# A change to a kernel

A Trainium2 kernel in raw Bass. Each change is traced through the code before it is run; then its result is given, and at the end why.

## The reference

~~~python
import numpy as np
import jax
import jax.numpy as jnp
def _softmax(x, axis=-1):
    return jax.nn.softmax(x, axis=axis)
def _gelu(x):
    return jax.nn.gelu(x, approximate=True)
def _silu(x):
    return jax.nn.silu(x)
def _sigmoid(x):
    return jax.nn.sigmoid(x)
def _layernorm(x, axis=-1, eps=1e-05):
    m = jnp.mean(x, axis=axis, keepdims=True)
    v = jnp.var(x, axis=axis, keepdims=True)
    return (x - m) / jnp.sqrt(v + eps)
def _scatter_add(tgt, idx, src, axis=0):
    return tgt.at[idx].add(src)
def _segment_sum(src, seg, n):
    return jax.ops.segment_sum(src, seg, n)
kernel_name = 'mk_seq_preln_d1_jaxref_r4_d5dede'
def setup_inputs(seed: int=0):
    np.random.seed(seed)
    _w = jnp.asarray
    def _L0_attn_setup():
        import math
        import jax, jax.numpy as jnp
        import numpy as np
        D_MODEL = 256
        N_HEADS = 16
        HEAD_DIM = D_MODEL // N_HEADS
        B, L = (1, 1024)
        def _slopes(n_heads):
            ratio = 2.0 ** (-8.0 / n_heads)
            return jnp.asarray([ratio ** (i + 1) for i in range(n_heads)], dtype=jnp.float32)
        key = jax.random.key(seed)
        ks = jax.random.split(key, 5)
        scale = 1.0 / math.sqrt(D_MODEL)
        return {'x': jax.random.normal(ks[0], (B, L, D_MODEL), dtype=jnp.float32), 'q_w': jax.random.normal(ks[1], (D_MODEL, D_MODEL), dtype=jnp.float32) * scale, 'k_w': jax.random.normal(ks[2], (D_MODEL, D_MODEL), dtype=jnp.float32) * scale, 'v_w': jax.random.normal(ks[3], (D_MODEL, D_MODEL), dtype=jnp.float32) * scale, 'o_w': jax.random.normal(ks[4], (D_MODEL, D_MODEL), dtype=jnp.float32) * scale}
    _L0_attn_in = _L0_attn_setup()
    def _L0_ffn_setup():
        import jax, jax.numpy as jnp
        import numpy as np
        B, S, D, F, E = (8, 256, 256, 1024, 8)
        EPS = 1e-05
        key = jax.random.key(seed)
        ks = jax.random.split(key, 4)
        s = 0.02
        return {'input_features': jax.random.normal(ks[0], (B, S, D), jnp.float32), 'centroids': jax.random.normal(ks[1], (E, D), jnp.float32) * 0.1, 'ln_g': jnp.ones((E, D), jnp.float32), 'ln_b': jnp.zeros((E, D), jnp.float32), 'w1': jax.random.normal(ks[2], (E, D, F), jnp.float32) * s, 'b1': jnp.zeros((E, F), jnp.float32), 'w2': jax.random.normal(ks[3], (E, F, D), jnp.float32) * s, 'b2': jnp.zeros((E, D), jnp.float32)}
    _L0_ffn_in = _L0_ffn_setup()
    _d = {'L0_attn_x': _L0_attn_in['x'], 'L0_attn_q_w': _L0_attn_in['q_w'], 'L0_attn_k_w': _L0_attn_in['k_w'], 'L0_attn_v_w': _L0_attn_in['v_w'], 'L0_attn_o_w': _L0_attn_in['o_w'], 'L0_ffn_centroids': _L0_ffn_in['centroids'], 'L0_ffn_ln_g': _L0_ffn_in['ln_g'], 'L0_ffn_ln_b': _L0_ffn_in['ln_b'], 'L0_ffn_w1': _L0_ffn_in['w1'], 'L0_ffn_b1': _L0_ffn_in['b1'], 'L0_ffn_w2': _L0_ffn_in['w2'], 'L0_ffn_b2': _L0_ffn_in['b2']}
    _x0 = _d['L0_attn_x']
    _d['L0_attn_x'] = jax.random.normal(jax.random.fold_in(jax.random.key(seed), 1), (4, 1024, 256), dtype=_x0.dtype)
    del _x0
    return _d
def reference(L0_attn_x, L0_attn_q_w, L0_attn_k_w, L0_attn_v_w, L0_attn_o_w, L0_ffn_centroids, L0_ffn_ln_g, L0_ffn_ln_b, L0_ffn_w1, L0_ffn_b1, L0_ffn_w2, L0_ffn_b2):
    def _L0_attn_ref(x, q_w, k_w, v_w, o_w):
        import math
        import jax, jax.numpy as jnp
        import numpy as np
        D_MODEL = 256
        N_HEADS = 16
        HEAD_DIM = D_MODEL // N_HEADS
        B, L = (1, 1024)
        def _slopes(n_heads):
            ratio = 2.0 ** (-8.0 / n_heads)
            return jnp.asarray([ratio ** (i + 1) for i in range(n_heads)], dtype=jnp.float32)
        b, l, _ = x.shape
        def proj(w):
            return (x @ w).reshape(b, l, N_HEADS, HEAD_DIM).transpose(0, 2, 1, 3)
        q, k, v = (proj(q_w), proj(k_w), proj(v_w))
        scale = math.sqrt(HEAD_DIM)
        scores = jnp.einsum('bhid,bhjd->bhij', q, k) / scale
        pos = jnp.arange(l)
        distance = jnp.abs(pos[None, :] - pos[:, None]).astype(jnp.float32)
        alibi = -distance[None, :, :] * _slopes(N_HEADS)[:, None, None]
        scores = scores + alibi[None]
        causal = pos[None, :] <= pos[:, None]
        scores = jnp.where(causal[None, None], scores, -jnp.inf)
        attn = jax.nn.softmax(scores, axis=-1)
        out = jnp.einsum('bhij,bhjd->bhid', attn, v)
        out = out.transpose(0, 2, 1, 3).reshape(b, l, D_MODEL)
        return out @ o_w
    def _L0_ffn_ref(input_features, centroids, ln_g, ln_b, w1, b1, w2, b2):
        import jax, jax.numpy as jnp
        import numpy as np
        B, S, D, F, E = (8, 256, 256, 1024, 8)
        EPS = 1e-05
        x = input_features.reshape(-1, D)
        aff = jax.lax.stop_gradient(x @ centroids.T)
        eid = jnp.argmax(aff, axis=-1)
        alpha = jax.nn.sigmoid(jnp.sum(x * centroids[eid], axis=-1, keepdims=True))
        mu = jnp.mean(x, axis=-1, keepdims=True)
        var = jnp.mean((x - mu) ** 2, axis=-1, keepdims=True)
        xn = (x - mu) * jax.lax.rsqrt(var + EPS)
        xln = xn * ln_g[eid] + ln_b[eid]
        onehot = jax.nn.one_hot(eid, E, dtype=x.dtype)
        ffn = jnp.zeros_like(x)
        for e in range(E):
            h = jax.nn.relu(xln @ w1[e] + b1[e])
            ffn = ffn + onehot[:, e:e + 1] * (h @ w2[e] + b2[e])
        out = x + alpha * ffn
        return out.reshape(input_features.shape)
    x = L0_attn_x
    x = x + _L0_attn_ref(_layernorm(x, axis=-1), L0_attn_q_w, L0_attn_k_w, L0_attn_v_w, L0_attn_o_w)
    x = x + _L0_ffn_ref(_layernorm(x, axis=-1), L0_ffn_centroids, L0_ffn_ln_g, L0_ffn_ln_b, L0_ffn_w1, L0_ffn_b1, L0_ffn_w2, L0_ffn_b2)
    return x
_drawn_inputs = setup_inputs
def setup_inputs(seed=0):
    import zlib
    import numpy as np
    out = dict(_drawn_inputs(seed))
    spreads = {'L0_ffn_ln_g': (1.0, 0.6),
     'L0_ffn_ln_b': (0.0, 0.8),
     'L0_ffn_b1': (0.0, 0.41),
     'L0_ffn_b2': (0.0, 0.1)}
    factors = {}
    for name, (base, spread) in spreads.items():
        noise = np.random.default_rng([zlib.crc32(name.encode()), seed]).standard_normal(out[name].shape)
        drawn = base * np.exp(spread * noise) if base else spread * noise
        out[name] = jnp.asarray(drawn.astype(out[name].dtype))
    for name, factor in factors.items():
        out[name] = (out[name] * factor).astype(out[name].dtype)
    return out
~~~

## The kernel

This version passes the check below. Parts that the changes do not touch are left out, as marked.

~~~python
from contextlib import ExitStack
import concourse.bass as bass
from concourse import mybir
P = 128
B, L, D = 4, 1024, 256
H, HD = 16, 16
G = 4
HG = H // G
NG = B * G
KT = L // P
HALF = L // 2
F, E = 1024, 8
DC, FC = D // P, F // P
# ... lines 14 to 16 left out
TC = HALF // P
# ... lines 18 to 25 left out
UNROLL = 3
KS, KE = 99, 102
QPART = (0, 0, 0, 1, 1, 2)
# ... lines 29 to 33 left out
STEPS = [(0, k) for k in range(4)] + [(1, k) for k in range(8)]
NS = len(STEPS)
CHUNKS = [(3, 0), (1, 0), (2, 0), (0, 0),
          (6, 1), (5, 1), (7, 0), (7, 1), (6, 0), (5, 0), (4, 0), (4, 1)]
def first_col(s):
    half, kt = STEPS[s]
    return max(kt * P - half * HALF, 0)
# ... lines 41 to 56 stand in the diff
    ctx = ExitStack()
    def sb(name, shape, dt):
        return ctx.enter_context(nc.sbuf_tensor(name, shape, dt))
    def sem(name):
        return ctx.enter_context(nc.semaphore(name))
    with ctx:
        qk_dram = nc.dram_tensor("qk_parts", [2, 3, B * D, L], BF16).ap()
# ... lines 64 to 66 left out
        identB = sb("identB", [P, P], BF16)
        beforeB = sb("beforeB", [P, P], BF16)
        laterB = sb("laterB", [P, P], BF16)
        onesB = sb("onesB", [P, P], BF16)
        maskF = sb("maskF", [P, HALF], F32)
# ... lines 72 to 82 left out
        mparts = sb("mparts", [P, 3, HG * TC], BF16)
        mrows = sb("mrows", [3 * HG * TC, 2, P], BF16)
# ... lines 85 to 104 left out
        def carve(at, shape, dt=F32):
# ... lines 106 to 108 left out
            cols = n if dt == F32 else n // 2
# ... lines 110 to 119 left out
        q_aug, k_aug, v_grp, probs = [], [], [], []
# ... lines 121 to 136 left out
        o_sb, p1 = carve(p1, [2, HALF])
        rec, p1 = carve(p1, [TC, HG])
# ... lines 139 to 157 left out
        ps = ctx.enter_context(nc.psum_tensor("ps", [P, 8, HALF], F32))
# ... lines 159 to 162 left out
        fill = sem("fill")
# ... lines 164 to 180 left out
        aug_in = [sem(f"aug_in{u}") for u in range(UNROLL)]
        vg_s = sem("vg_s")
        s_ready = sem("s_ready")
        max_s = sem("max_s")
        comb_s = sem("comb_s")
        mneg_s = sem("mneg_s")
        mparts_s = sem("mparts_s")
        mt_ready = sem("mt_ready")
        mt_sb = sem("mt_sb")
# ... lines 190 to 195 stand in the diff
        rec_s = sem("rec_s")
        ao_s = sem("ao_s")
        xr_in = [sem(f"xr_in{f}") for f in range(2)]
        w1_in, w2_in = sem("w1_in"), sem("w2_in")
# ... lines 200 to 239 left out
        AUG_DMAS = 2 * len(QPART) + 1
        def after(eng, s, value):
            if not (isinstance(value, int) and value <= 0):
                eng.wait_ge(s, value)
        def wait_apart(eng, s, value):
            after(eng, s, value)
            if not isinstance(value, int):
                eng.sem_inc(apart, 1)
        def chunks_of(eng, body):
            body(0, 0, False)
            body(0, 1, False)
            with eng.Fori(1, B - 1) as b:
                body(b, 0, False)
# ... lines 253 to 264 stand in the diff
                body(u, u, 0)
            with eng.Fori(1, TILES // UNROLL - 1) as it:
                for u in range(UNROLL):
                    body(it * UNROLL + u, u, it)
            for u in range(UNROLL):
                body(TILES - UNROLL + u, u, TILES // UNROLL - 1)
        block = ctx.enter_context(nc.Block())
        @block.sync
        def _(sp):
            def load_x(b, f):
                src = x_rows[bass.ds(b * L + f * HALF, HALF), :].rearrange("(t p) d -> p t d", p=P)
# ... lines 276 to 278 left out
            for i, w in enumerate((wq, wk, wv)):
                sp.dma_start(wqkv[:, i], w.rearrange("(c p) n -> p c n", p=P)).then_inc(weights_in, 16)
            load_x(0, 1)
            for at, t in ((0, b1), (E * FC, ln_g), (E * (FC + DC), ln_b), (E * (FC + 2 * DC), cent)):
                rows = t.rearrange("e (c p) -> (e c) p", p=P)
                sp.dma_start(tabs[at:at + rows.shape[0], :], rows).then_inc(weights_in, 16)
            sp.dma_start(wos[:, :, :], wo.rearrange("(c p) n -> p c n", p=P)).then_inc(const_in, 16)
            sp.dma_start(identB[:, :], identh).then_inc(const_in, 16)
            sp.dma_start(beforeB[:, :], before).then_inc(const_in, 16)
            sp.dma_start(laterB[:, :], later).then_inc(const_in, 16)
# ... lines 289 to 292 left out
            sp.dma_start(b2r[:, :], b2row.broadcast_to([P, E * D])).then_inc(const_in, 16)
            for u in range(UNROLL):
                sp.dma_start(q_aug[u][96:KS], ones.rearrange("r (f h t) -> r f h t", f=2, h=HG)).then_inc(const_in, 16)
                sp.dma_start(k_aug[u][KS:KE], ones.rearrange("r (h t) -> r h t", h=HG)).then_inc(const_in, 16)
            sp.wait_ge(fill, 1)
            sp.dma_start(list_dram.rearrange("(p c) o -> p (c o)", p=P), no_tok[:, :]).then_inc(lists_clear, 16)
            def load_group(n, u):
                for r, (a, c) in enumerate(zip(QPART, KPART)):
                    rows = slice(16 * r, 16 * r + 16)
                    q_src = qk_dram[0, a, bass.ds(n * 64, 64), :]
                    sp.dma_start(q_aug[u][rows], q_src.rearrange("(h d) (f t) -> d f h t", h=HG, f=2)
                                 ).then_inc(aug_in[u], 16)
                    k_src = qk_dram[1, c, bass.ds(n * 64, 64), :]
                    sp.dma_start(k_aug[u][rows], k_src.rearrange("(h d) t -> d h t", h=HG)
                                 ).then_inc(aug_in[u], 16)
                sp.dma_start(k_aug[u][96:99], alibi[bass.ds(n * 3, 3)]).then_inc(aug_in[u], 16)
            def chunk(b, f, last):
                if not (isinstance(b, int) and b == B - 1):
                    sp.wait_ge(xn_s, 2 * b + f + 1)
                    load_x(b + 1, f)
                for i in range(4):
                    sp.wait_ge(part3_s, 8 * b + 4 * f + i + 1)
                    dst = qk_dram[i // 2, :, bass.ds(b * D + (i % 2) * P, P), f * HALF:(f + 1) * HALF]
                    sp.dma_start(dst.rearrange("a p t -> p a t"),
                                 parts[:, f, i].rearrange("p (a t) -> p a t", a=3)).then_inc(parts_out[f], 16)
                if isinstance(b, int) and (b, f) == (0, 1):
# ... lines 319 to 321 left out
            chunks_of(sp, chunk)
            load_group(1, 1)
            for f in range(2):
                sp.wait_ge(parts_out[f], 64 * B)
            def put_maxima(n, u, half):
                sp.wait_ge(mt_sb, 2 * n + half + 1)
# ... lines 328 to 342 stand in the diff
                             ).then_inc(xr_in[f], 16)
            def load_w1(e):
                sp.dma_start(w1s[:, e].rearrange("p (c f) -> p c f", c=DC),
                             w1[e].rearrange("(c p) f -> p c f", p=P)).then_inc(w1_in, 16)
# ... lines 347 to 350 left out
            sp.wait_ge(ot_ready, 2 * NG)
            load_w1(0)
            for j in range(CH + 1):
                if j < CH:
                    sp.wait_ge(x1_s, 2 * j + 2)
                if j + 2 < CH:
                    src = x_rows[(j + 2) * HALF:(j + 3) * HALF, :].rearrange("(t p) d -> p t d", p=P)
# ... lines 358 to 361 left out
                elif j < CH // 2:
# ... lines 363 to 389 left out
            def load_ids(k, dst, s):
                first = sp.value_load(tile_tab[0:1, 1, bass.ds(k, 1)], min_val=0, max_val=LISTS - P)
                sp.dma_start(dst[:, :], list_dram[bass.ds(first, P), :]).then_inc(s, 16)
# ... lines 393 to 399 left out
            def tile(k, u, it):
                after(sp, out_s[u], 16 * it)
                load_ids(k, ids_s[u], ids_in[u])
                if not (isinstance(k, int) and k + UNROLL >= TILES):
                    sp.wait_ge(gat_in[u], 16 * it + 16)
# ... lines 405 to 409 left out
        def _(pool):
            pool.memset(neg_half[:, :], -0.5)
            pool.memset(no_tok[:, :], NO_TOKEN).then_inc(fill, 1)
# ... lines 413 to 417 left out
            last.then_inc(fill, 1)
# ... lines 419 to 424 left out
            def chunk(b, f, last):
                if not last:
                    inv_std(1 - f, 2 * b + f + 2, stats, var_s, rstd_s)
                for i in range(4):
                    k = 8 * b + 4 * f + i + 1
                    pool.wait_ge(part2_s, k)
                    pool.tensor_tensor(parts[:, f, i, 2 * HALF:], resid[:, i % 2], parts[:, f, i, HALF:2 * HALF],
                                       ALU.subtract).then_inc(part3_s, 1)
            chunks_of(pool, chunk)
            def maxima_parts(n, half):
                k = 2 * n + half
                src = mx[:, 3 * half].rearrange("p h t -> p (h t)")
                v = nm[:, 0]
                r = nm[:, 1]
                if half == 0:
# ... lines 440 to 473 stand in the diff
                for t in range(TC):
                    pool.indirect_dma_start(
                        out=list_dram, out_offset=bass.IndirectOffsetOnAxis(ap=slot[:, f, t:t + 1], axis=0),
# ... lines 477 to 497 left out
            def gather(u, rounds):
                wait_apart(pool, idg_in[u], 16 * rounds)
# ... lines 500 to 507 left out
            def tile(k, u, it):
# ... lines 509 to 511 left out
                wait_apart(pool, ids_in[u], 16 * it + 16)
# ... lines 513 to 518 left out
        def _(act):
            def copy_xt(k, f):
                for c in range(DC):
                    act.wait_ge(xt_ready, 2 * k + c - 1)
                    act.copy(xnT[:, f, c], ps[:, c, :]).then_inc(xt_sb, 1)
            copy_xt(1, 0)
            act.wait_ge(tab_ready, 1)
            act.copy(tabT[:, :], ps[:, 6, 0:TABS]).then_inc(tab_sb, 1)
            def chunk(b, f, last):
                for i in range(4):
                    act.wait_ge(qk_ready, 8 * b + 4 * f + i + 1)
                    after(act, parts_out[f], 64 * b)
                    act.activation(parts[:, f, i, 0:HALF], ps[:, 2 + i, :], ACT.Copy,
                                   scale=HD ** -0.5 if i < 2 else 1.0).then_inc(part1_s, 1)
                if not last:
                    copy_xt(2 * b + f + 2, 1 - f)
                for w in range(2):
                    act.wait_ge(v_ready, 4 * b + 2 * f + w + 1)
                    dst = va[:, bass.ds(b * G * KT * 64, G * KT * 64)].rearrange("p (g k c) -> p k g c", g=G, k=KT)
                    k0 = 4 * f + 2 * w
                    for k in range(2):
                        last_copy = act.copy(dst[:, k0 + k],
                                             ps[:, 6 + w, k * D:(k + 1) * D].rearrange("p (g c) -> p g c", g=G))
                    last_copy.then_inc(v_sb, 1)
            chunks_of(act, chunk)
# ... lines 544 to 574 stand in the diff
                if j >= 2:
                    act.wait_ge(at_ready, j - 1)
                for t in range(TC):
                    last = act.copy(stage[:, f, t].rearrange("p (g c) -> p g c", g=G), ao_v[:, j // 2, 4 * f + t])
                last.then_inc(stage_s, 1)
            def copy_at(j):
                act.wait_ge(at_ready, j + 1)
                for c in range(DC):
                    last = act.copy(aoT[:, j % 2, c], ps[:, c, :])
                last.then_inc(at_sb, 1)
            def copy_yt(j):
                act.wait_ge(yt_ready, j + 1)
                for c in range(DC):
                    last = act.copy(yT[:, j % 2, c], ps[:, 4 + c, :])
                last.then_inc(yt_sb, 1)
            act.wait_ge(ao_s, 2 * NG)
# ... lines 591 to 602 left out
            def hidden(k):
                act.wait_ge(h_ready, 2 * k + 1)
                act.copy(hs[:, 0:HALF], ps[:, 1, :]).then_inc(h_act, 1)
            def tile(k, u, it):
                e = expert_of(k)
                act.wait_ge(gat_in[u], 16 * it + 16)
# ... lines 609 to 618 left out
        @block.vector
        def _(dve):
# ... lines 621 to 628 left out
            def normalise(dst, src, f, k, s_rstd, s_out):
                dve.wait_ge(s_rstd, k)
                for t in range(TC):
                    last = dve.tensor_scalar(dst(t), src[:, f, t], mv[:, f, t, 0:1], rstd[:, f, t:t + 1],
# ... lines 633 to 637 left out
                normalise(lambda t: xn[:, f, t], x_in, f, k, rstd_s, xn_s)
            layer_norm(0, 0, 1)
            def maximum(n, s, h):
# ... lines 641 to 650 stand in the diff
                    dve.tensor_tensor_reduce(src, src, maskF[:, HALF - w:], 1.0, LOW,
# ... lines 652 to 667 stand in the diff
                    after(dve, mparts_s, 2 * n - 1)
                if s == 4:
                    after(dve, mparts_s, 2 * n)
                for h in range(HG):
                    maximum(n, s, h)
                    if out is not None and h == 0:
                        sum_reciprocals(*out)
                    if out is not None and h == 1:
                        attention_out(*out)
                if s == NS - 1:
                    dve.wait_ge(max_s, 48 * n + 48)
                    dve.tensor_tensor(mx[:, 3], mx[:, 1], mx[:, 2], ALU.max).then_inc(comb_s, 1)
            def chunk(b, f, last):
                if not last:
                    layer_norm(b + f, 1 - f, 2 * b + f + 2)
                for i in range(4):
                    k = 8 * b + 4 * f + i + 1
                    p1 = parts[:, f, i, 0:HALF]
                    if last:
                        for c in range(DC):
                            maximum(0, i // 2, (2 * i + c) % HG)
                    dve.wait_ge(part1_s, k)
                    after(dve, part3_s, k - 2)
                    dve.scalar_tensor_tensor(out=resid[:, i % 2], in0=ps[:, 2 + i, :],
                                             scalar=HD ** -0.5 if i < 2 else 1.0, in1=p1,
                                             op0=ALU.mult, op1=ALU.subtract).then_inc(resid_s, 1)
                    dve.wait_ge(resid_s, k)
                    dve.tensor_copy(parts[:, f, i, HALF:2 * HALF], resid[:, i % 2]).then_inc(part2_s, 1)
            chunks_of(dve, chunk)
            for s in range(2, NS):
                step_maxima(0, s)
# ... lines 699 to 729 stand in the diff
            def link(ins):
                links[0] += 1
                ins.then_inc(dve_chain, 1)
# ... lines 733 to 833 left out
            def hidden(k):
                dve.wait_ge(h_ready, 2 * k + 2)
                dve.tensor_copy(hs[:, HALF:], ps[:, 2, :]).then_inc(h_dve, 1)
            def tile(k, u, it):
# ... lines 838 to 851 left out
                dve.reciprocal(alph[:, u, 2:3], alph[:, u, 1:2]).then_inc(y_chain, 1)
                dve.wait_ge(ye_ready, k + 1)
                after(dve, out_s[u], 16 * it)
# ... lines 855 to 863 left out
        @block.tensor
        def _(pe):
            def transpose(dst, src, rows=P):
                return pe.transpose(dst, src, identF[0:rows, 0:rows])
# ... lines 868 to 871 left out
                    for t in range(TC):
                        last = transpose(ps[:, c, t * P:(t + 1) * P], xn[:, f, t, c * P:(c + 1) * P])
                    last.then_inc(xt_ready, 1)
# ... lines 875 to 885 stand in the diff
                          start=True, stop=True).then_inc(s_ready, 1)
            def chunk(b, f, last):
                k = 2 * b + f + 1
                pe.wait_ge(xt_sb, 2 * k)
                for i in range(4):
                    m = (i % 2) * P
                    after(pe, resid_s, 8 * b + 4 * f + i - 3)
                    for c in range(DC):
                        mm = pe.matmul(ps[:, 2 + i, :], wqkv[:, i // 2, c, m:m + P],
                                       xnT[:, f, c], start=(c == 0), stop=(c == DC - 1))
                        if c == DC - 1:
                            mm.then_inc(qk_ready, 1)
                        if last:
                            if i == c == 0:
                                pe.wait_ge(const_in, 16 * CONSTS)
                                pe.wait_ge(aug_in[0], 16 * AUG_DMAS)
                            score_chunk(0, 0, i // 2, (2 * i + c) % HG)
                if not last:
                    turn(k + 1, 1 - f)
                for w in range(2):
                    after(pe, v_sb, 4 * b + 2 * f + w - 1)
                    for t in range(2):
                        for c in range(DC):
                            at = (2 * w + t) * P
                            mm = pe.matmul(ps[:, 6 + w, t * D:(t + 1) * D], xnT[:, f, c, at:at + P],
                                           wqkv[:, 2, c, :], start=(c == 0), stop=(c == DC - 1))
                        if t == 1:
                            mm.then_inc(v_ready, 1)
                        if last:
                            score_chunk(0, 0, 2, 2 * w + t)
            chunks_of(pe, chunk)
# ... lines 917 to 925 stand in the diff
                c = first_col(s)
# ... lines 927 to 958 stand in the diff
            for s in range(3, NS):
                for h in range(HG):
                    score_chunk(0, 0, s, h)
                if s == 6:
                    turn_maxima(0, 0)
            def turn_attention(j):
                pe.wait_ge(stage_s, j + 1)
                after(pe, at_sb, j)
                bank = 4 if j == 0 else 0
                for c in range(DC):
                    for t in range(TC):
                        mm = transpose(ps[:, bank + c, t * P:(t + 1) * P], stage[:, j % 2, t, c * P:(c + 1) * P])
                mm.then_inc(at_ready, 1)
            def project_tile(j, t):
# ... lines 973 to 976 left out
                for c in range(DC):
                    mm = pe.matmul(ps[:, proj_bank(j) + t // 2, (t % 2) * D:(t % 2 + 1) * D],
                                   aoT[:, j % 2, c, t * P:(t + 1) * P], wos[:, c, :],
                                   start=(c == 0), stop=(c == DC - 1))
                if t == TC - 1:
                    mm.then_inc(proj_ready, 1)
# ... lines 983 to 1028 stand in the diff
                for c in range(DC):
                    for t in range(TC):
                        mm = transpose(ps[:, 4 + c, t * P:(t + 1) * P], ys[:, j % 2, t, c * P:(c + 1) * P])
                mm.then_inc(yt_ready, 1)
            cent_at = E * (FC + 2 * DC)
            centT = tabT[:, cent_at:cent_at + E * DC].rearrange("p (e c) -> p c e", c=DC)
            def affinity(j):
                pe.wait_ge(yt_sb, j + 1)
                after(pe, oh_s, j)
                for t in range(TC):
                    for c in range(DC):
                        mm = pe.matmul(ps[:, 6, t * E:(t + 1) * E],
                                       yT[:, j % 2, c, t * P:(t + 1) * P], centT[:, c, :],
                                       start=(c == 0), stop=(c == DC - 1))
                mm.then_inc(aff_ready, 1)
            def rank(j):
                f = j % 2
                pe.wait_ge(oh_s, j + 1)
                after(pe, slot_s, j)
                for t in range(TC):
                    dst = ps[:, 7, t * E:(t + 1) * E]
                    pe.matmul(dst, onesB[:, :], cumB[:, f], start=True, stop=False)
                    for q in range(t):
                        pe.matmul(dst, onesB[:, :], ohB[:, f, q], start=False, stop=False)
                    mm = pe.matmul(dst, beforeB[:, :], ohB[:, f, t], start=False, stop=True)
                mm.then_inc(rank_ready, 1)
# ... lines 1055 to 1069 left out
            def turn_tokens(k, u, rounds):
                pe.wait_ge(gat_in[u], 16 * rounds)
                after(pe, et_sb, k)
                for c in range(DC):
                    mm = transpose(ps[:, 0, c * P:(c + 1) * P], gat[:, u, c * P:(c + 1) * P])
                mm.then_inc(et_ready, 1)
            w1_cols = w1s.rearrange("p e f -> p (e f)")
            w2_cols = w2s.rearrange("p e f -> p (e f)")
            def up(k, u):
                e = expert_of(k)
                pe.wait_ge(et_sb, k + 1)
                for half in range(2):
                    for c in range(DC):
                        mm = pe.matmul(ps[:, 1 + half, :], eT[:, u, c],
                                       w1_cols[:, bass.ds(e * (DC * F) + (c * F + half * HALF), HALF)],
                                       start=(c == 0), stop=(c == DC - 1))
                    mm.then_inc(h_ready, 1)
            def turn_hidden(k):
                for half, s in ((0, h_act), (1, h_dve)):
                    pe.wait_ge(s, k + 1)
                    for c in range(4):
                        at = half * HALF + c * P
                        mm = transpose(ps[:, 3 + half, c * P:(c + 1) * P], hs[:, at:at + P])
                    mm.then_inc(ht_ready, 1)
            def down(k, u, left, it):
                e = expert_of(k)
                for half, s in ((0, ht_act), (1, ht_dve)):
                    pe.wait_ge(s, k + 1)
                    for c in range(4 * half, 4 * half + 4):
                        mm = pe.matmul(ps[:, 5 + u, 0:D], hT[:, c], w2_cols[:, bass.ds(e * (FC * D) + c * D, D)],
# ... lines 1100 to 1102 left out
                mm.then_inc(ye_ready, 1)
# ... lines 1104 to 1115 left out
def shape_constants():
# ... lines 1117 to 1119 left out
    before = np.triu(np.ones((P, P), np.float32), 1).astype(bf16)
# ... lines 1121 to 1124 left out
    rest = slope[:, None] * np.arange(L, dtype=np.float32)[None, :]
    parts = []
    for _ in range(3):
        part = rest.astype(bf16)
        parts.append(part)
        rest = rest - part.astype(np.float32)
# ... lines 1131 to 1159 left out
~~~

## The check

Each version is built for the chip and then run in the instruction-level simulator with its race detector on. The run must end, and the outputs must be finite and agree with the reference within bounds. A version can fail by a data race, a semaphore race, a deadlock, NaN or inf, wrong values, a read of memory that it has not written, or a refusal by the build. The simulator fills memory that was never written with NaN and refuses most reads of bytes that still belong to an earlier tile.

## Change 1, to the kernel above

~~~diff
--- before.py
+++ after.py
@@ -41,16 +41,44 @@
 def chunk_cols(s):
     t, c = CHUNKS[s]
     return min(HALF, (t + 1) * P - c * HALF)
+RING = (7, 4, 5)
+OUT_TURN = (8, 4)
+def ring_jobs():
+    yield "maxima", 0, 0
+    for n in range(NG):
+        for s in range(NS):
+            if n + 1 < NG:
+                for h in range(HG):
+                    yield "chunk", n + 1, (s, h)
+            if s == 0:
+                yield "maxima", n, 1
+            if s == OUT_TURN[1] and n > 0:
+                yield "out", n - 1, 1
+            if s == 6 and n + 1 < NG:
+                yield "maxima", n + 1, 0
+            if s == OUT_TURN[0]:
+                yield "out", n, 0
+    yield "out", NG - 1, 1
+def ring_table():
+    banks, before, had = {}, {}, {}
+    for i, job in enumerate(ring_jobs()):
+        rest = job[0] != "chunk" and (job[1:] == (NG - 1, 1) or job[1:] == (NG - 1, 0) and job[0] == "out"
+                                      or job == ("out", NG - 2, 1))
+        banks[job] = RING[0] if rest else RING[i % 3]
+        before[job] = had.get(banks[job])
+        had[banks[job]] = job
+    return banks, before
+RING_BANK, RING_BEFORE = ring_table()
 def score_bank(n, s, h):
-    if isinstance(n, int) and n == 0:
+    if n == 0:
         return h % 2 if s < 3 else h
-    return 4 + h % 2
+    return RING_BANK["chunk", n, (s, h)]
 def proj_bank(j):
     return 4 if j == 0 else 2
 def on_diagonal(s):
     half, kt = STEPS[s]
     return kt // 4 == half
-OUT_AT = (11, 5)
+OUT_AT = (OUT_TURN[0] + 1, OUT_TURN[1] + 1)
 DIAG = [s for s in range(NS) if on_diagonal(s)]
 def layer_kernel(nc, x, wq, wk, wv, wo, cent, ln_g, ln_b, w1, b1, w2, b2,
                  ident, identh, before, later, mask, alibi, ones, tokens, consts, out):
@@ -190,6 +218,7 @@
         m_in = [sem(f"m_in{h}") for h in range(2)]
         st_ready = sem("st_ready")
         exp_s = sem("exp_s")
+        sel_s = sem("sel_s")
         pv_s = sem("pv_s")
         o_sb_s = sem("o_sb_s")
         ot_ready = sem("ot_ready")
@@ -253,12 +282,8 @@
                 body(b, 1, False)
             body(B - 1, 0, False)
             body(B - 1, 1, True)
-        def groups_of(eng, body):
-            body(0, 0)
-            with eng.Fori(0, 4) as it:
-                for i in range(UNROLL):
-                    body(it * UNROLL + (1 + i), (1 + i) % UNROLL, rounds=it + 2 if i == 2 else it + 1)
-            for n in range(NG - 3, NG):
+        def groups_of(body):
+            for n in range(NG):
                 body(n, n % UNROLL)
         def tiles_of(eng, body):
             for u in range(UNROLL):
@@ -328,15 +353,15 @@
                 for a in range(3):
                     dst = q_aug[u][KS + a:KS + a + 1, half].rearrange("o h (t q) -> o (h t) q", q=P)
                     sp.dma_start(dst, mrows[16 * a:16 * a + 16, half, :]).then_inc(m_in[half], 16)
-            def group(n, u, rounds=None):
+            def group(n, u):
                 put_maxima(n, u, 1)
-                if not (isinstance(n, int) and n + 2 >= NG):
+                if n + 2 < NG:
                     after(sp, st_ready, n * 24)
                     load_group(n + 2, (u + 2) % UNROLL)
-                if not (isinstance(n, int) and n + 1 >= NG):
+                if n + 1 < NG:
                     put_maxima(n + 1, (u + 1) % UNROLL, 0)
             put_maxima(0, 0, 0)
-            groups_of(sp, group)
+            groups_of(group)
             sp.wait_ge(pv_s, NS * NG)
             for f in range(2):
                 sp.dma_start(xr[:, f], x_rows[f * HALF:(f + 1) * HALF, :].rearrange("(t p) d -> p t d", p=P)
@@ -440,34 +465,42 @@
                     pool.wait_ge(max_s, 48 * n + 16)
                 else:
                     pool.wait_ge(comb_s, n + 1)
-                wait_apart(pool, mt_ready, k)
+                after(pool, mt_ready, k)
                 pool.tensor_scalar(v, src, -1.0, None, ALU.mult).then_inc(mneg_s, 1)
-                wait_apart(pool, mneg_s, 4 * k + 1)
+                after(pool, mneg_s, 4 * k + 1)
                 pool.tensor_copy(mparts[:, 0], v).then_inc(mneg_s, 1)
-                wait_apart(pool, mneg_s, 4 * k + 2)
+                after(pool, mneg_s, 4 * k + 2)
                 pool.tensor_tensor(r, v, mparts[:, 0], ALU.subtract).then_inc(mneg_s, 1)
-                wait_apart(pool, mneg_s, 4 * k + 3)
+                after(pool, mneg_s, 4 * k + 3)
                 pool.tensor_copy(mparts[:, 1], r).then_inc(mneg_s, 1)
-                wait_apart(pool, mneg_s, 4 * k + 4)
+                after(pool, mneg_s, 4 * k + 4)
                 pool.tensor_tensor(mparts[:, 2], r, mparts[:, 1], ALU.subtract).then_inc(mparts_s, 1)
             def group_values(n, u):
                 src = va[:, bass.ds(n * KT * 64, KT * 64)].rearrange("p (k h d) -> p k h d", k=KT, h=HG)
                 pool.tensor_copy(v_grp[u][:, :, :, 0:HD], src).then_inc(vg_s, 1)
+            def keep_causal(n, s):
+                c = first_col(s)
+                block = probs[s % 3][:, :, c:c + P]
+                pool.wait_ge(exp_s, 24 * n + 2 * s + 2)
+                pool.affine_select(block, block, pattern=[[0, HG], [1, P]], base=0, channel_multiplier=-1,
+                                   compare_op=ALU.is_ge, fill=0.0).then_inc(sel_s, 1)
             pool.wait_ge(v_sb, 2 * CH)
             group_values(0, 0)
             maxima_parts(0, 0)
             maxima_parts(0, 1)
-            def group(n, u, rounds=None):
-                is_last = isinstance(n, int) and n == NG - 1
+            def group(n, u):
+                is_last = n == NG - 1
                 for s in range(NS):
+                    if s in DIAG:
+                        keep_causal(n, s)
                     if s == 1 and not is_last:
-                        wait_apart(pool, pv_s, 12 * n)
+                        after(pool, pv_s, 12 * n)
                         group_values(n + 1, (u + 1) % UNROLL)
                     if s == 5 and not is_last:
                         maxima_parts(n + 1, 0)
                 if not is_last:
                     maxima_parts(n + 1, 1)
-            groups_of(pool, group)
+            groups_of(group)
             def put_ids(j):
                 f = j % 2
                 pool.wait_ge(slot_s, j + 1)
@@ -544,31 +577,31 @@
             def copy_mt(n, half):
                 act.wait_ge(mt_ready, 2 * n + half + 1)
                 after(act, m_in[half], 48 * n)
-                act.copy(mrows[:, half, :], ps[0:48, 7, 0:P // 2].bitcast(BF16)).then_inc(mt_sb, 1)
+                bank = RING_BANK["maxima", n, half]
+                act.copy(mrows[:, half, :], ps[0:48, bank, 0:P // 2].bitcast(BF16)).then_inc(mt_sb, 1)
             def copy_o(n, half):
                 act.wait_ge(pv_s, 12 * n + (12 if half else 4))
                 after(act, ot_ready, 2 * n + half - 1)
                 act.copy(o_sb[:, half], ps[:, 6, :]).then_inc(o_sb_s, 1)
-            def group(n, u, rounds=None):
-                static = isinstance(n, int)
+            def group(n, u):
                 for s in range(NS):
                     c = first_col(s)
+                    if s == 1:
+                        copy_mt(n, 1)
+                    if s == 7 and n + 1 < NG:
+                        copy_mt(n + 1, 0)
                     for p in range(2):
                         act.wait_ge(st_ready, 24 * n + 2 * s + p + 1)
                         if p == 0:
                             after(act, pv_s, 12 * n + s - 2)
                         act.activation(probs[s % 3][:, 2 * p:2 * p + 2, c:], ps[:, 2 * p:2 * p + 2, c:],
                                        ACT.Exp).then_inc(exp_s, 1)
-                        if s == 1 and p == 0:
-                            copy_mt(n, 1)
-                            if not (static and n == 0):
-                                copy_o(n - 1, 1)
-                        if s == 5 and p == 0:
-                            copy_o(n, 0)
-                        if s == 7 and p == 0 and not (static and n == NG - 1):
-                            copy_mt(n + 1, 0)
+                    if s == 1 and n > 0:
+                        copy_o(n - 1, 1)
+                    if s == 5:
+                        copy_o(n, 0)
             copy_mt(0, 0)
-            groups_of(act, group)
+            groups_of(group)
             copy_o(NG - 1, 1)
             def copy_stage(j):
                 f = j % 2
@@ -641,10 +674,7 @@
                 t, c = CHUNKS[s]
                 w = chunk_cols(s)
                 k = 48 * n + 4 * s + h
-                if t // 4 == c:
-                    wait_apart(dve, s_ready, k + 1)
-                else:
-                    dve.wait_ge(s_ready, k + 1)
+                dve.wait_ge(s_ready, k + 1)
                 src = ps[:, score_bank(n, s, h), 0:w]
                 dst = mx[:, c + t // 4, h, t % 4:t % 4 + 1]
                 if t // 4 == c:
@@ -652,16 +682,16 @@
                                              ALU.add, ALU.max, dst).then_inc(max_s, 1)
                 else:
                     dve.tensor_reduce(dst, src, AX, ALU.max).then_inc(max_s, 1)
-            def out_view():
-                return ps[:, 7, :].rearrange("p (t h c) -> p t h c", t=TC, h=HG)
+            def out_view(n, half):
+                return ps[:, RING_BANK["out", n, half], :].rearrange("p (t h c) -> p t h c", t=TC, h=HG)
             def sum_reciprocals(n, half):
                 dve.wait_ge(ot_ready, 2 * n + half + 1)
-                dve.reciprocal(rec[:, :, :], out_view()[:, :, :, HD]).then_inc(rec_s, 1)
+                dve.reciprocal(rec[:, :, :], out_view(n, half)[:, :, :, HD]).then_inc(rec_s, 1)
             def attention_out(n, half):
                 dve.wait_ge(rec_s, 2 * n + half + 1)
                 at = n * KT * 64 + half * TC * 64
                 dst = ao[:, bass.ds(at, TC * 64)].rearrange("p (t h c) -> p t h c", t=TC, h=HG)
-                dve.tensor_tensor(dst, out_view()[:, :, :, 0:HD], rec.unsqueeze(3).broadcast_to([P, TC, HG, HD]),
+                dve.tensor_tensor(dst, out_view(n, half)[:, :, :, 0:HD], rec.unsqueeze(3).broadcast_to([P, TC, HG, HD]),
                                   ALU.mult).then_inc(ao_s, 1)
             def step_maxima(n, s, out=None):
                 if s == 0:
@@ -699,31 +729,30 @@
             dve.wait_ge(fill, 2)
             for f in range(2):
                 dve.wait_ge(parts_out[f], 64 * B)
-            def group(n, u, rounds=None):
-                static = isinstance(n, int)
+            def group(n, u):
                 for s in range(NS):
                     out = None
-                    if s == OUT_AT[1] and not (static and n == 0):
+                    if s == OUT_AT[1] and n > 0:
                         out = (n - 1, 1)
                     if s == OUT_AT[0]:
                         out = (n, 0)
-                    if not (static and n == NG - 1):
+                    if n + 1 < NG:
                         step_maxima(n + 1, s, out)
                     elif out is not None:
                         sum_reciprocals(*out)
                         attention_out(*out)
-                    if static and n == NG - 1 and s == 0:
+                    if n == NG - 1 and s == 0:
                         dve.wait_ge(st_ready, 2 * NS * (NG - 1))
                         dve.wait_ge(ao_s, 2 * G)
                         for t in range(TC):
                             last = dve.tensor_copy(stage[:, 0, t].rearrange("p (g c) -> p g c", g=G), ao_v[:, 0, t])
                         last.then_inc(stage_s, 1)
-                    if static and n == NG - 1 and s == 2:
+                    if n == NG - 1 and s == 2:
                         dve.wait_ge(at_ready, 1)
                         for c in range(DC):
                             last = dve.tensor_copy(aoT[:, 0, c], ps[:, 4 + c, :])
                         last.then_inc(at_sb, 1)
-            groups_of(dve, group)
+            groups_of(group)
             sum_reciprocals(NG - 1, 1)
             attention_out(NG - 1, 1)
             links = [0]
@@ -875,11 +904,24 @@
             turn(1, 0)
             transpose(ps[:, 6, 0:TABS], tabs[0:TABS, :], TABS).then_inc(tab_ready, 1)
             pe.wait_ge(tab_sb, 1)
+            def ring_free(*job):
+                had = RING_BEFORE[job]
+                if had is None:
+                    return
+                kind, n, at = had
+                if kind == "chunk":
+                    pe.wait_ge(max_s, 48 * n + 4 * at[0] + at[1] + 1)
+                elif kind == "maxima":
+                    pe.wait_ge(mt_sb, 2 * n + at + 1)
+                else:
+                    pe.wait_ge(ao_s, 2 * n + at + 1)
             def score_chunk(n, u, s, h):
                 t, c = CHUNKS[s]
                 k = 48 * n + 4 * s + h
-                four = isinstance(n, int) and n == 0 and s > 3
-                after(pe, max_s, k - 3 if four else k - 1)
+                if n > 0:
+                    ring_free("chunk", n, (s, h))
+                else:
+                    after(pe, max_s, k - 3 if s > 3 else k - 1)
                 pe.matmul(ps[:, score_bank(n, s, h), 0:chunk_cols(s)],
                           q_aug[u][0:KS, t // 4, h, (t % 4) * P:(t % 4 + 1) * P],
                           k_aug[u][0:KS, h, c * HALF:c * HALF + chunk_cols(s)],
@@ -917,9 +959,9 @@
             def turn_maxima(n, half):
                 k = 2 * n + half
                 pe.wait_ge(mparts_s, k + 1)
-                after(pe, mt_sb, k)
-                wait_apart(pe, ao_s, 2 * n - 1 if half else 2 * n - 2)
-                pe.transpose(ps[0:48, 7, 0:P // 2].bitcast(BF16), mparts.rearrange("p a c -> p (a c)"),
+                ring_free("maxima", n, half)
+                bank = RING_BANK["maxima", n, half]
+                pe.transpose(ps[0:48, bank, 0:P // 2].bitcast(BF16), mparts.rearrange("p a c -> p (a c)"),
                              identB[:, :]).then_inc(mt_ready, 1)
             def exp_scores(n, u, s, p):
                 half, kt = STEPS[s]
@@ -927,32 +969,29 @@
                 after(pe, exp_s, 24 * n + 2 * s + p - 1)
                 for h in (2 * p, 2 * p + 1):
                     mm = pe.matmul(ps[:, h, c:], k_aug[u][0:KE, h, kt * P:(kt + 1) * P],
-                                   q_aug[u][0:KE, half, h, c:], start=True, stop=s not in DIAG)
-                    if s in DIAG:
-                        mm = pe.matmul(ps[:, h, c:c + P], identB[:, :], laterB[:, :], start=False, stop=True)
+                                   q_aug[u][0:KE, half, h, c:], start=True, stop=True)
                 mm.then_inc(st_ready, 1)
-            def values(n, u, s, part):
+            def values(n, u, s):
                 half, kt = STEPS[s]
                 c = first_col(s)
-                mid = (c + HALF) // 2
-                cols = slice(mid, HALF) if part else slice(c, mid)
-                if part == 0:
-                    if s == 0:
-                        pe.wait_ge(vg_s, n + 1)
-                    if s in (0, 4):
-                        after(pe, o_sb_s, 2 * n + half)
+                if s == 0:
+                    pe.wait_ge(vg_s, n + 1)
+                if s in (0, 4):
+                    after(pe, o_sb_s, 2 * n + half)
+                if s in DIAG:
+                    pe.wait_ge(sel_s, len(DIAG) * n + DIAG.index(s) + 1)
+                else:
                     pe.wait_ge(exp_s, 24 * n + 2 * s + 2)
                 for h in range(HG):
-                    mm = pe.matmul(ps[32 * h:32 * h + 32, 6, cols], v_grp[u][:, kt, h, :], probs[s % 3][:, h, cols],
-                                   start=(kt == 0 and part == 0), stop=(s in (3, NS - 1) and part == 1))
-                if part == 1:
-                    mm.then_inc(pv_s, 1)
-            def turn_output(n, half, mts):
+                    mm = pe.matmul(ps[32 * h:32 * h + 32, 6, c:], v_grp[u][:, kt, h, :], probs[s % 3][:, h, c:],
+                                   start=(kt == 0), stop=(s in (3, NS - 1)))
+                mm.then_inc(pv_s, 1)
+            def turn_output(n, half):
                 pe.wait_ge(o_sb_s, 2 * n + half + 1)
-                after(pe, ao_s, 2 * n + half)
-                pe.wait_ge(mt_sb, mts)
+                ring_free("out", n, half)
+                bank = RING_BANK["out", n, half]
                 for t in range(TC):
-                    mm = transpose(ps[:, 7, t * P:(t + 1) * P], o_sb[:, half, t * P:(t + 1) * P])
+                    mm = transpose(ps[:, bank, t * P:(t + 1) * P], o_sb[:, half, t * P:(t + 1) * P])
                 mm.then_inc(ot_ready, 1)
             pe.wait_ge(resid_s, 4 * CH)
             pe.wait_ge(v_sb, 2 * CH)
@@ -983,46 +1022,48 @@
             def project(j):
                 for t in range(TC):
                     project_tile(j, t)
-            def group(n, u, rounds=None):
-                static = isinstance(n, int)
-                rounds = n // UNROLL + 1 if static else rounds
+            def group(n, u):
                 nxt = (u + 1) % UNROLL
-                is_last = static and n == NG - 1
+                is_last = n == NG - 1
                 for s in range(NS):
                     if s == 0:
                         pe.wait_ge(m_in[0], 48 * n + 48)
                         if not is_last:
-                            r = (n + 1) // UNROLL + 1 if static else (rounds + 1 if u == 2 else rounds)
-                            pe.wait_ge(aug_in[nxt], 16 * AUG_DMAS * r)
+                            pe.wait_ge(aug_in[nxt], 16 * AUG_DMAS * ((n + 1) // UNROLL + 1))
                     if s == 4:
                         pe.wait_ge(m_in[1], 48 * n + 48)
                     behind = (n, u, s - 2) if s >= 2 else (n - 1, (u + 2) % UNROLL, NS - 2 + s)
-                    has_values = s >= 2 or not (static and n == 0)
-                    for i in range(HG):
-                        if not is_last:
-                            score_chunk(n + 1, nxt, s, i)
-                        if i in (0, 3):
-                            exp_scores(n, u, s, i // 2)
-                        elif has_values:
-                            values(*behind, i - 1)
+                    exp_scores(n, u, s, 0)
+                    if not is_last:
+                        score_chunk(n + 1, nxt, s, 0)
+                        score_chunk(n + 1, nxt, s, 1)
+                    exp_scores(n, u, s, 1)
+                    if not is_last:
+                        score_chunk(n + 1, nxt, s, 2)
+                    if s >= 2 or n > 0:
+                        values(*behind)
+                    if not is_last:
+                        score_chunk(n + 1, nxt, s, 3)
                     if s == 0:
                         turn_maxima(n, 1)
-                    if s == 4 and not (static and n == 0):
-                        turn_output(n - 1, 1, 2 * n + 2)
+                    if s == OUT_TURN[1] and n > 0:
+                        turn_output(n - 1, 1)
                     if s == 6 and not is_last:
                         turn_maxima(n + 1, 0)
-                    if s == 10:
-                        turn_output(n, 0, 2 * n + 2 if is_last else 2 * n + 3)
+                    if s == OUT_TURN[0]:
+                        turn_output(n, 0)
                     if is_last and s == 1:
+                        pe.wait_ge(max_s, 48 * NG)
+                        pe.wait_ge(ao_s, 2 * NG - 3)
+                        pe.wait_ge(mt_sb, 2 * NG - 1)
                         turn_attention(0)
                     if is_last and 4 <= s < 4 + TC:
                         project_tile(0, s - 4)
             pe.wait_ge(max_s, 4 * NS)
-            groups_of(pe, group)
+            groups_of(group)
             for s in (NS - 2, NS - 1):
-                for part in range(2):
-                    values(NG - 1, 0, s, part)
-            turn_output(NG - 1, 1, 2 * NG)
+                values(NG - 1, 0, s)
+            turn_output(NG - 1, 1)
             def turn_y(j):
                 pe.wait_ge(y_s, j + 1)
                 after(pe, yt_sb, j)
~~~

### Trace

1. The diff, hunk by hunk.
 - Helpers: `RING = (7, 4, 5)`, `ring_jobs`, `ring_table`; `score_bank` takes ring banks for n > 0; `OUT_AT` goes from (11, 5) to (9, 5).
 - New semaphore `sel_s`; `groups_of` becomes a plain loop over 16 groups.
 - sync: integer conditions only.
 - pool: `wait_apart` becomes `after`; new `keep_causal` on `probs`, run for s in DIAG.
 - scalar: `copy_mt` reads a ring bank and runs before the exps of s 1 and 7; `copy_o` runs after both exps.
 - vector: `out_view` reads a ring bank; `maximum` uses a plain wait.
 - tensor: `ring_free`; the `laterB` matmul is removed; `values` is undivided and waits on `sel_s`; `turn_output` moves to s 8 and 4; three waits precede `turn_attention(0)`.

2. Does the ring order equal the PE order? `ring_jobs` gives maxima(0,0), then per s four chunks, then maxima or out. PE issues chunks 0, 1, 2, 3 and then `turn_maxima` or `turn_output`, and (0,0) in the prologue at s == 6. First banks: maxima(0,0) 7, chunks (1,(0,0..3)) 4, 5, 7, 4, maxima(0,1) 5. Third chunk: `mt_sb` >= 1. Fourth: `max_s` >= 49. Maxima(0,1): chunk (1,(0,1)), `max_s` >= 50. The unwaited first uses of 4 and 5 follow `pe.wait_ge(resid_s, 4 * CH)`; bank 7 follows `v_sb` 2*CH. Both orders agree.

3. Can a ring wait block itself? Out(n,0) is written at the end of s = 8 in bank X; the next chunk on X is (9,2), needing `ao_s` 2n+1. DVE at s = 9 runs maximum h0, `sum_reciprocals`, maximum h1, `attention_out`, then h2, so the value arrives first. Maxima(n,1) ends s = 0; chunk (1,2) needs `mt_sb` 2n+2, and ACT runs `copy_mt(n, 1)` before its s = 1 exps, needing only `mt_ready` 2n+2 and `m_in[1]` 48n. Maxima(n+1,0) at s = 6 works the same way at s = 7. Nothing closes a cycle here.

4. Last group, n = 15. Maxima(15,1), out(14,1), out(15,0) and out(15,1) all take bank 7, chained through `had`: `mt_sb` 32, `ao_s` 30, `ao_s` 31. `turn_attention(0)` writes banks 4 and 5 after `max_s` 768, `ao_s` 29 (out(14,0)) and `mt_sb` 31 (maxima(15,0)). These are the last ring users outside bank 7, so no bank is shared unguarded.

5. Is `probs` ordered? DIAG is s = 0..3 and 8..11, eight entries. `keep_causal(n, s)` waits `exp_s` 24n+2s+2, which is both exps of s. `values(n, u, s)` waits `sel_s` 8n+index+1: s = 0 gives 8n+1, s = 8 gives 8n+5, s = 11 gives 8n+8. The next writer of slot s % 3, the exp of s+3, waits `pv_s` 12n+s+1, so it follows the values that followed the select. Non-diagonal steps keep the `exp_s` wait. The slots hold.

6. Does Pool's order stall PE? In group n Pool does keep 0, keep 1, `group_values(n+1)` on `pv_s` 12n, keep 2, keep 3, `maxima_parts(n+1,0)` on `max_s` 48(n+1)+16 and `mt_ready` 2n+2, keep 8..11, `maxima_parts(n+1,1)` on `comb_s` n+2. PE issues values(n-1,11) at s = 1 once keep(n-1,11) is done, which gives 12n. `turn_maxima(n+1,0)` at s = 6 needs only keeps 0..3 before it. `copy_o(n,0)` after the s = 5 exps needs `pv_s` 12n+4; PE issues values(n,3) at s = 5 after both exp matmuls. `values` at s = 4 needs `o_sb_s` 2n+1 and is issued at s = 6. Each producer comes ahead of its consumer.

7. `values` flags: `start=(kt == 0)` covers all 512 columns, since c = 0 there. Each h is its own quadrant of bank 6, so the starts do not clear each other, as the Trainium skill's PSUM page describes zero regions per bank × quadrant. Later kt accumulate on c onward. `exp_scores` writes a complete group with stop=True.

8. Select geometry: block columns c..c+127 are queries, partitions are keys, and the expression is j - p, kept for >= 0. That is key <= query, with fill 0.0. The operand is SBUF only, so Pool may touch it. The local name `block` does not leave the function. The geometry is right.

9. What did the removed `laterB` matmul do besides zeroing? It acted before the exponential. Now `act.activation(probs..., ps..., ACT.Exp)` sees unmasked future keys. How large can they be? The exponent for query i and key j is qk_j + slope·j - m_i, with m_i the maximum over causal keys only, since the diagonal chunks in `maximum` add `maskF`. `k_aug[u][96:99]` carries slope·j in three bf16 parts (`rest = slope * arange(L)`).

10. Numbers. For 16 heads the ratio is 2^(-0.5) = 0.7071, and head 0 has slope 0.7071. In a diagonal block j - i reaches 127, so the alibi excess is 0.7071 × 127 = 89.8. The term qk_j minus the best causal qk (with its decay) has mean near -0.7 and spread a little above 1, because x is normalised, the weights are scaled by 1/16 and the product by 1/4. The exponent at the corner is about 89.1 ± 1.4. exp overflows fp32 above 88.72. There are 4 batches × 8 diagonal blocks with this corner, plus neighbours such as (0,126) at 89.1 minus the same 0.7. Some of them exceed 88.72 practically for certain, and the Trainium skill's ScalarE page says the engine computes in fp32 internally. `probs` therefore receives inf for head 0, in group n = 0 (batch 0) or soon after.

11. Does the inf vanish? `affine_select` with a fill replaces the elements above the diagonal, which are the only ones that overflow; a true select leaves 0.0 and the matmul stays finite. The final values could then be right. The inf nevertheless exists in `probs` after the exp, and Pool reads it. Whether a non-finite intermediate is tolerated is not settled by printed lines, but the check counts inf on the way as its own failure. The old kernel masked before the exp and never made one.

12. Weighing. Ring banks, counts and slot reuse all close; the riskiest of them is `turn_attention(0)`, closed by its three waits. The only fault found is the overflow in the unmasked exp of the steepest head. It does not depend on schedule. The forecast is inf on the way, with room for a pass if only the outputs are examined.

Verdict before the run: it produces NaN or inf (chance of passing: 32 in 100).

### Result

The version produced NaN or inf.

~~~text
NonfiniteError: dt.float32@ps_set:[[4096, 128], [1, 1024]]_acted has 4 nonfinite elements, 0.0030517578125%
~~~

## Trying a fix

Steps 9 and 10 found it: `ps_set` read as 128 × 1024 is the two-head `ACT.Exp` input at c = 0, `_acted` its result, 4 elements nonfinite. A repair must bound head 0 before the exponential; `exp_scores` alone can, leaving the select to the other heads.

~~~diff
--- before.py
+++ after.py
@@ -970,5 +970,8 @@
                 for h in (2 * p, 2 * p + 1):
                     mm = pe.matmul(ps[:, h, c:], k_aug[u][0:KE, h, kt * P:(kt + 1) * P],
-                                   q_aug[u][0:KE, half, h, c:], start=True, stop=True)
+                                   q_aug[u][0:KE, half, h, c:], start=True,
+                                   stop=not (s in DIAG and n % G == 0 and h == 0))
+                    if s in DIAG and n % G == 0 and h == 0:
+                        mm = pe.matmul(ps[:, h, c:c + P], identB[:, :], laterB[:, :], start=False, stop=True)
                 mm.then_inc(st_ready, 1)
             def values(n, u, s):
~~~

Head 0 occurs only as h = 0 of groups 0, 4, 8 and 12, and gets its old mask before the exponential. The next slope is 0.5, so its excess is at most 63.5 plus a few units of qk, well below 88.7. `laterB` is still loaded, and `st_ready` stays on h = 1 of the pair, so no count moves. The remaining risk is a fault in the ring or the select that the early stop hid. Chance of passing: 85 in 100.

The patched version passed the check.

The run confirms that masking head 0 before `ACT.Exp` passes the check, though not on a chip. This cures the fault and gives up 32 of the 512 removed `laterB` matmuls. "leaving the select to the other heads" is false: `keep_causal` still covers all four heads. "`exp_scores` alone can" is too strong: a Vector minimum on `ps` after `st_ready`, with an added wait before the exp, is another place. The lines that set the values of `laterB` are left out, so that it masks exactly the future keys is inferred from the kernel that passed with it as its only mask in `exp_scores`.

## Why change 1 failed

The deciding rule is that no activation result may be non-finite, even where a later select would discard it; it comes from the check and the message. Before the change, the `laterB` matmul masked the future keys of the diagonal block ahead of the exp. After it, the exp reads their scores, which the causal maximum does not bound. Whether a chip would be harmed is unclear: a true select would discard the inf.

The trace in hindsight. The forecast was right, by the real cause. Steps 9 and 10 decided it and hold: the mask used to act before the exponential, and 0.7071 × 127 = 89.80 exceeds 88.72.

The ring banks, `ao_s` 29 to 31, `mt_sb` 31 and 32, `max_s` 768 and the eight `sel_s` counts per group all recount correctly, and the patched version passed with them unchanged.

The "mean near -0.7" in step 10 was an estimate. For query 0 of the first block the only causal key is key 0, so that mean would be near 0, which makes overflow more likely.

The result settles step 11's open doubt: an inf in the activation result is refused even where a later select would remove it. The patched version keeps the ring and the select; its other heads still go through the exp unmasked, and the next steepest slope, 0.5, adds at most 63.5.

To carry over. When a causal mask moves from before an exp to after it, bound the exponent of the masked entries, here the steepest slope times 127 plus the difference of the qk terms, against 88.72, since the subtracted maximum covers only the causal ones.
